# A change to a kernel

A Trainium2 kernel in raw Bass. Each change is traced through the code before it is run; then its result is given, and at the end why.

## The inputs

The reference program's inputs, by name, type and shape:

~~~text
x: float32 [64, 64, 512]
cond_2048: float32 [64, 512]
L0_cond_W_emb: float32 [512, 1024]
L0_cond_b_emb: float32 [1024]
L0_cond_g_norm: float32 [512]
L0_cond_W_qkv: float32 [512, 1536]
L0_cond_g_q: float32 [32]
L0_cond_g_k: float32 [32]
L0_cond_W_out: float32 [512, 512]
L2_cond_W_ih: float32 [512, 1536]
L2_cond_W_hh: float32 [512, 1536]
L2_cond_b_ih: float32 [1536]
L2_cond_b_hh: float32 [1536]
L3_cond_coupling: float32 [512, 512]
L3_cond_bias: float32 [512]
~~~

## The kernel

This version passes the check below. Parts that the changes do not touch are left out, as marked.

~~~python
from contextlib import ExitStack
import concourse.bass as bass
from concourse import mybir
ALU = mybir.AluOpType
ACT = mybir.ActivationFunctionType
AX = mybir.AxisListType
F32 = mybir.dt.float32
F16 = mybir.dt.float16
I32 = mybir.dt.int32
WS = 64.0
PART = 128
EPS = 1e-6
# ... lines 13 to 15 left out
HEADS = 16
# ... lines 17 to 34 left out
        self.n, self.half, self.u = n, half, u
        self.before = half - 1 if u == 0 else half
# ... lines 37 to 39 left out
def need(eng, sem, value):
    if isinstance(value, int) and value <= 0:
        return
    eng.wait_ge(sem, value)
def program(nc, x, x_turned, cond, cond_turned, vectors, gains, W_emb, W_qkv, W_out, W_ih, W_hh, coupling_turned, out, rows_dram, wih_dram):
    B, T, D = x.shape
    KC = D // PART
    G3 = W_ih.shape[1]
    DH = D // HEADS
    NPAIR = B // 2
    TOK = 2 * T
    assert TOK == PART and KC == 4 and B == 64 and T == 64
    with ExitStack() as ctx:
        def sb(name, shape, dt=F32, stack=ctx):
            return stack.enter_context(nc.sbuf_tensor(name, shape, dt))
        def sem(name, stack=ctx):
            return stack.enter_context(nc.semaphore(name))
        XR = sb("XR", [PART, KC, B, T])
        condT = sb("condT", [PART, KC, B])
        ident = sb("ident", [PART, PART])
        Wx = sb("Wx", [PART, 2, KC, G3], F16)
        later = dict(
            Wih=Wx, Whh=sb("Whh", [PART, 2, KC, G3], F16), Cp=sb("Cp", [PART, 2, KC, D], F16),
            seedRZ=sb("seedRZ", [PART, 2, KC, B]), seedN=sb("seedN", [PART, 2, KC, B]),
            biasF=sb("biasF", [PART, KC, B]), alphas=sb("alphas", [PART, 1]), pshift=sb("pshift", [PART, 1]))
# ... lines 65 to 71 stand in the diff
        x2_done, x2_first = sem("x2_done"), sem("x2_first")
        ts_ = sb("ts", [PART, 2, KC, B], F16)
        first4 = sb("first4", [PART, 4, KC, B])
        block = ctx.enter_context(nc.Block())
        with ExitStack() as s:
            attention_and_sampling(nc, ctx, s, block, banks, S, x2_done, x2_first, ts_, first4, XR, condT, ident, Wx, later, x, x_turned, cond, cond_turned,
                                   vectors, gains, W_emb, W_qkv, W_out, W_ih, W_hh, coupling_turned, rows_dram, wih_dram)
        with ExitStack() as s:
            recurrences(nc, ctx, s, block, banks, S, x2_done, x2_first, ts_, first4, XR, condT, later, out)
def attention_and_sampling(nc, sems, ctx, block, banks, S_, x2_done, x2_first, ts_, first4, XR, condT, ident, Wx, later, x, x_turned, cond, cond_turned,
                           vectors, gains, W_emb, W_qkv, W_out, W_ih, W_hh, coupling_turned, rows_dram, wih_dram):
    B, T, D = x.shape
    KC = D // PART
    G3 = W_ih.shape[1]
    DH = D // HEADS
    NP = B // 2
    N0, N1, N2, N3 = (Pair(NP - d, (NP - d) // 2, (NP - d) % 2) for d in (1, 2, 3, 4))
    FIRST2 = [Pair(n, 0, n) for n in range(2)]
    THIRD = Pair(2, 1, 0)
    Whh, Cp, Wih = later["Whh"], later["Cp"], later["Wih"]
    seedRZ, seedN, biasF, alphas, pshift = (later[n] for n in ("seedRZ", "seedN", "biasF", "alphas", "pshift"))
    Wqkv = Wx
    def sb(name, shape, dt=F32):
        return ctx.enter_context(nc.sbuf_tensor(name, shape, dt))
    def sem(name):
        return sems.enter_context(nc.semaphore(name))
# ... lines 98 to 109 left out
    sq = front[:, 5:7, :]
    xn = [front[:, 7 + u, :].bitcast(F16).rearrange("p (i c n) -> p i c n", i=2, c=KC) for u in range(2)]
    QK, X, QK_X = slice(0, 2 * HEADS), slice(2 * HEADS, 2 * HEADS + 1), slice(0, 2 * HEADS + 1)
    ss, ms, lm, rs, rt = (sb(n, [PART, 2 * HEADS + 1]) for n in ("ss", "ms", "lm", "rs", "rt"))
# ... lines 114 to 116 left out
    qkT = first4[:, :, :, :].rearrange("p a c b -> p (a c b)").bitcast(F16).rearrange("p (v i c n) -> p v i c n", i=2, v=2, c=KC)
    hs0 = first4[:, 0, :, :].rearrange("p c b -> p (c b)").bitcast(F16).rearrange("p (i c b) -> p i c b", i=2, c=KC)
    xs0, xs1 = (first4[:, k, :, :].rearrange("p c b -> p (c b)").bitcast(F16).rearrange("p (i n) -> p i n", i=2) for k in (1, 3))
    Q0 = first4[:, 2, :, :]
    S = sb("S", [PART, HEADS, T])
# ... lines 122 to 146 left out
    psA, psB, psQ, psO = (banks[n] for n in ("psA", "psB", "psQ", "psO"))
# ... lines 148 to 151 left out
    psE = psQ[:, 0, :].rearrange("p (m b) -> p m b", m=2 * KC)
# ... lines 153 to 167 left out
    def of_b(p, b):
        return XR[:, :, p.n * 2 + b, :]
    def of_pair(p):
        return XR[:, :, p.n * 2:p.n * 2 + 2, :]
    condT_in, vectors_in = sem("condT_in"), sem("vectors_in")
    wemb_in, wqkv_in = [sem(f"wemb_in{c}") for c in range(KC)], [sem(f"wqkv_in{k}") for k in range(2 * KC)]
    cond_hi, cond_lo, we_hi, we_lo, wt_done = (sem(n) for n in ("cond_hi", "cond_lo", "we_hi", "we_lo", "wt_done"))
    consts, grid_step, rows_ready, rows_out, w1_ready = (sem(n) for n in ("consts", "grid_step", "rows_ready", "rows_out", "w1_ready"))
    w1_T, emb_done = sem("w1_T"), sem("emb_done")
    wq_hi, wq_ready, w_scaled = (sem(n) for n in ("wq_hi", "wq_ready", "w_scaled"))
    wv_hi, wv_ready, mod_ready, gain_step = (sem(n) for n in ("wv_hi", "wv_ready", "mod_ready", "gain_step"))
    x_in = [sem(f"x_in{u}") for u in range(2)]
    xr_in = [sem(f"xr_in{u}") for u in range(4)]
    rows_in = [sem(f"rows_in{u}") for u in range(2)]
    um_first, us_first = sem("um_first"), sem("us_first")
    last_blank, x1_moved, last_moved = sem("last_blank"), sem("x1_moved"), sem("last_moved")
    ssx_done, ms_done, lm_done, guess_done, rs_step = (
        sem(n) for n in ("ssx_done", "ms_done", "lm_done", "guess_done", "rs_step"))
    rs_T, xr_done, xa_done, xb_done = sem("rs_T"), sem("xr_done"), sem("xa_done"), sem("xb_done")
# ... lines 187 to 197 stand in the diff
    cp_in, wo_in, wo_plus, wo_hi, wo_lo, cp_hi, cp_lo, wr_hi, wr_lo = (
        sem(n) for n in ("cp_in", "wo_in", "wo_plus", "wo_hi", "wo_lo", "cp_hi", "cp_lo", "wr_hi", "wr_lo"))
    wr_in = [sem(f"wr_in{k}") for k in range(2)]
    ph_done, pl_done, pt_in, exp_half = sem("ph_done"), sem("pl_done"), sem("pt_in"), sem("exp_half")
    wih_out = [sem(f"wih_out{u}") for u in range(2)]
# ... lines 203 to 329 left out
    def _(pool):
# ... lines 331 to 427 left out
        nc.gpsimd.tensor_tensor(hs0[:, 1, :, :], condT[:, :, :], hs0[:, 0, :, :], ALU.subtract).then_inc(S_["hs_ready"], 1)
# ... lines 429 to 439 left out
        pool.wait_ge(S_["xs_hi"], 1)
        nc.gpsimd.tensor_tensor(xs0[:, 1, :], XR[:, :, :, 0].rearrange("p c b -> p (c b)"), xs0[:, 0, :], ALU.subtract)\
            .then_inc(S_["xs_ready"], 1)
        pool.wait_ge(S_["xs_hi"], 2)
        nc.gpsimd.tensor_tensor(xs1[:, 1, :], XR[:, :, :, 1].rearrange("p c b -> p (c b)"), xs1[:, 0, :], ALU.subtract)\
            .then_inc(S_["xs_ready"], 1)
# ... lines 446 to 448 left out
    def _(act):
        def a(out, in_, f=ACT.Copy, **k):
            return nc.scalar.activation(out, in_, f, **k)
# ... lines 452 to 455 left out
        def squares_x(p):
            act.wait_ge(x_in[p.u], p.half * 16 + 16)
            need(act, ms_done, p.n)
            need(act, ssq_done, (p.n - 2) * 2)
            need(act, ssx_done, p.n)
            a(sq[:, 1, :], xtok[p.u][:, :], ACT.Square, scale=X_SCALE, accum_out=ss[:, X]).then_inc(ssx_done, 1)
        def high_qk(p, n):
            act.wait_ge(qn_done if n else q_gained, p.n * 2 + 2 if n else p.n + 1)
# ... lines 464 to 470 stand in the diff
                a(o, t, scale=gqk[:, 0:1]).then_inc(qk_hi, 1)
            else:
                a(o, t).then_inc(qk_hi, 1)
        def high_wr(k):
# ... lines 475 to 496 left out
        def squares_qk(p, n):
# ... lines 498 to 501 left out
            a(sq[:, n, :], psQ[:, n, :], ACT.Square).then_inc(sq_done, 1)
        def guess(k, cols):
            act.wait_ge(ms_done, k + 1)
            a(lm[:, cols], ms[:, cols], ACT.Ln).then_inc(lm_done, 1)
# ... lines 506 to 508 left out
        def high_v(p):
            act.wait_ge(qkv_done, p.n * 3 + 3)
            need(act, mix_done, p.n - 1)
            a(Vt[p.u][:, 0, :], psQ[:, 2, :]).then_inc(v_hi, 1)
        def high_halves(p, h):
            act.wait_ge(p_done, p.n * 2 + h + 1)
# ... lines 515 to 521 stand in the diff
            act.wait_ge(mn_done, p.n + 1)
            need(act, pl_done, p.n * 2)
            for s in range(lo, hi):
                e = a(S[:, s, :], psB[:, s // 8, s % 8 * T:(s % 8 + 1) * T], ACT.Exp, scale=-1.0, bias=mn[:, s:s + 1],
                      accum_out=den[:, s:s + 1])
# ... lines 527 to 537 left out
        def high_x1(p):
            x1 = x1_of(p)
            act.wait_ge(x1_done, p.n + 1)
            if p.n < N2.n:
# ... lines 542 to 643 left out
        act.wait_ge(S_["marked"], 2)
        a(psB[:, 0, :], seedRZ[:, :, :, :].rearrange("p v c b -> p (v c b)")).then_inc(S_["seeded_rz"], 1)
        a(psB[:, 1, :], seedN[:, :, :, :].rearrange("p v c b -> p (v c b)")).then_inc(S_["seeded_n"], 1)
# ... lines 647 to 655 left out
        a(th0, Q0, ACT.Tanh).then_inc(S_["th_done"], 1)
        high_x1(N0)
    @block.vector
    def _(dve):
        v = nc.vector
        STEPS = 3
        def low_qk(p, n):
            dve.wait_ge(qk_hi, p.n * 2 + n + 1)
            v.tensor_tensor(qkh[:, n, 1, :], psA[:, n, :], qkh[:, n, 0, :], ALU.subtract).then_inc(qk_low, 1)
        def low_qk_turned(p, n):
            dve.wait_ge(qk_hi, p.n * 2 + n + 1)
            need(dve, sc_done, p.n)
            t = psA[:, n, :].rearrange("p (c n) -> p c n", c=KC)
            if n == 0:
# ... lines 670 to 676 stand in the diff
            need(dve, xn_ready, p.n)
            v.tensor_tensor(xa[:, :, :, :].rearrange("p c b t -> p c (b t)"), of_pair(p).rearrange("p c b t -> p c (b t)"),
                            rsT.unsqueeze(1).broadcast_to([PART, KC, PART]), ALU.mult).then_inc(xr_done, 1)
        def build(p, b):
            dve.wait_ge(rows_in[b], p.n * 16 + 16)
# ... lines 682 to 694 left out
        def means(cols, qk, x):
# ... lines 696 to 699 left out
            v.tensor_scalar(ms[:, cols], ss[:, cols], 1.0 / DH, EPS * WS * WS, ALU.mult, ALU.add).then_inc(ms_done, 1)
        def newton(k, cols):
            m, r, t = ms[:, cols], rs[:, cols], rt[:, cols]
            dve.wait_ge(guess_done, k + 1)
            v.tensor_tensor(t, r, r, ALU.mult).then_inc(rs_step, 1)
            dve.wait_ge(rs_step, k * STEPS + 1)
            v.scalar_tensor_tensor(out=t, in0=t, scalar=-0.5, in1=m, op0=ALU.mult, op1=ALU.mult).then_inc(rs_step, 1)
            dve.wait_ge(rs_step, k * STEPS + 2)
            v.scalar_tensor_tensor(out=r, in0=t, scalar=1.5, in1=r, op0=ALU.add, op1=ALU.mult).then_inc(rs_step, 1)
        def sums_qk(p, n):
            dve.wait_ge(sq_done, p.n * 2 + n + 1)
            v.tensor_reduce(ss[:, n * HEADS:(n + 1) * HEADS], sq[:, n, :].rearrange("p (h d) -> p h d", d=DH), AX.X, ALU.add)\
                .then_inc(ssq_done, 1)
        def scale_qk(p):
            dve.wait_ge(rs_step, (p.n + 3) * STEPS)
            to = sq if p.n == NP - 1 else psA
            for n in range(2):
                v.tensor_tensor(to[:, n, :].rearrange("p (h d) -> p h d", d=DH), psQ[:, n, :].rearrange("p (h d) -> p h d", d=DH),
                                rs[:, n * HEADS:(n + 1) * HEADS].unsqueeze(2).broadcast_to([PART, HEADS, DH]), ALU.mult)\
                    .then_inc(qn_done, 1)
                if n == 0 and p.n < NP - 1:
                    dve.wait_ge(qn_done, p.n * 2 + 1)
                    v.tensor_tensor(psA[:, 0, :], psA[:, 0, :], gain_row[:, :], ALU.mult).then_inc(q_gained, 1)
        def low_v(p):
            dve.wait_ge(v_hi, p.n + 1)
            v.tensor_tensor(Vt[p.u][:, 1, :], psQ[:, 2, :], Vt[p.u][:, 0, :], ALU.subtract).then_inc(v_ready, 1)
        def low_p(p, h):
            dve.wait_ge(pt_hi, (p.n - N1.n) * 2 + h + 1)
# ... lines 728 to 741 stand in the diff
                            mn[:, :].unsqueeze(2).broadcast_to([PART, HEADS, T]), ALU.subtract).then_inc(sub_done, 1)
        def sum_p(p):
            dve.wait_ge(exp_done, p.n + 1)
            v.tensor_reduce(den[:, :], S[:, :, :], AX.X, ALU.add).then_inc(den_done, 1)
            dve.wait_ge(den_done, short(p))
# ... lines 747 to 753 left out
        def weigh(p, b, ts):
            return v.tensor_tensor(um[b][:, :, :, ts].rearrange("p c v t -> p (c v) t"),
                                   psL[b][:, :, :, ts].rearrange("p c v t -> p (c v) t"),
                                   WT[:, :, :, bass.ds(p.n * 2 + b, 1)].rearrange("p c v a -> p (c v) a")
                                   .broadcast_to([PART, 2 * KC, ts.stop - ts.start]), ALU.mult)
# ... lines 759 to 767 left out
        def low_o(p):
            dve.wait_ge(o_hi, p.n + 1)
            v.tensor_tensor(oT[:, 1, :, :], psO[:, :, :], oT[:, 0, :, :], ALU.subtract).then_inc(o_ready, 1)
        def residual(p):
            dve.wait_ge(proj_done, p.n + 1)
            r = of_pair(p).rearrange("p c b t -> p c (b t)")
            v.scalar_tensor_tensor(out=r, in0=psO[:, :, :], scalar=1.0 / (WS * WS), in1=r,
                                   op0=ALU.mult, op1=ALU.add).then_inc(x1_done, 1)
        def low_wq(k):
            dve.wait_ge(wq_hi, k + 1 if k < 2 * KC else k - 1)
            v.scalar_tensor_tensor(out=wq_piece(k, 1), in0=wq32_piece(k), scalar=WS, in1=wq_piece(k, 0),
                                   op0=ALU.mult, op1=ALU.subtract).then_inc(wq_ready, 1)
        def low_we(c):
            dve.wait_ge(we_hi, c + 1)
            v.scalar_tensor_tensor(out=We[1][:, c, :], in0=we32[c], scalar=WS, in1=We[0][:, c, :],
                                   op0=ALU.mult, op1=ALU.subtract).then_inc(we_lo, 1)
# ... lines 784 to 809 left out
        def grid_rows():
# ... lines 811 to 813 left out
            for c in range(2):
                last = v.tensor_scalar(i0h[:, c, :], i0, 1.0, float(-c * PART), ALU.mult, ALU.add)
# ... lines 816 to 981 left out
        build(N2, 1)
        residual(N1)
        weigh_taps(N2, 0)
        low_o(N0)
        build(N1, 0)
        weigh_taps(N2, 1)
# ... lines 988 to 993 left out
        dve.wait_ge(S_["th_done"], 1)
        v.tensor_tensor(ts_[:, 1, :, :], th0, ts_[:, 0, :, :], ALU.subtract).then_inc(S_["ts_ready"], 1)
# ... lines 996 to 998 left out
    def _(pe):
        mm = nc.tensor.matmul
        TERMS = ((0, 0), (0, 1), (1, 0))
        def turn_qk(p):
            pe.wait_ge(qn_done, p.n * 2 + 2)
            pe.wait_ge(qk_low, p.n * 2)
# ... lines 1005 to 1011 stand in the diff
            if n == 0:
                need(pe, qn_done, p.n * 2 - 1)
                need(pe, um_done, p.n * 2 - 7)
            elif n == 1:
# ... lines 1016 to 1021 left out
            for c in chunks:
# ... lines 1023 to 1025 left out
                    pe.wait_ge(wq_ready, n * KC + c + 1 - (2 if n == 2 else 0))
                for t, (i, j) in enumerate(TERMS):
                    last = mm(psQ[:, n, :], xn[p.u][:, i, c, :], Wqkv[:, j, c, n * D:(n + 1) * D],
                              start=(c == 0 and t == 0), stop=(c == KC - 1 and t == 2))
            if chunks[-1] == KC - 1:
# ... lines 1031 to 1046 stand in the diff
            pe.wait_ge(xr_done, late)
            need(pe, exp_done, p.n)
            for c in range(4):
                for b in range(2):
                    for t, (i, j) in enumerate(TERMS):
                        for r in range(4):
                            rows_ = slice(r * DH, (r + 1) * DH)
                            last = mm(psB[(r % 2) * T:(r % 2 + 1) * T, r // 2, (c * 2 + b) * T:(c * 2 + b + 1) * T],
                                      qkT[rows_, 0, i, c, b * T:(b + 1) * T], qkT[rows_, 1, j, c, b * T:(b + 1) * T],
                                      start=(t == 0), stop=(t == 2))
            last.then_inc(sc_done, 1)
        def sample(p, b):
            pe.wait_ge(e_built, p.n * 2 + b + 1)
            if p.n in (N2.n, N0.n):
                pe.wait_ge(last_moved, 48 if p.n == N2.n else 96)
            else:
                pe.wait_ge(x1_moved, min(p.n + 1, N2.n + 1) * 48)
# ... lines 1064 to 1067 left out
            for m in range(KC):
                for c in range(KC):
                    for i in range(2):
                        last = mm(o[:, m, :, :], E_of(p, b)[:, c, m * PART:(m + 1) * PART], x1_of(p)[:, :, i, c, b, :],
                                  start=(c == 0 and i == 0), stop=(c == KC - 1 and i == 1))
            last.then_inc(samp_done, 1)
        def sample_last(b, tap):
# ... lines 1075 to 1080 left out
            for m in range(KC):
                for c in range(KC):
                    for i in range(2):
                        last = mm(psL[b][:, m, tap, :], E_of(N0, b)[:, c, m * PART:(m + 1) * PART], x1_of(N0)[:, tap, i, c, b, :],
                                  start=(c == 0 and i == 0), stop=(c == KC - 1 and i == 1))
            if tap:
                last.then_inc(samp_done, 1)
        def mix(p, b):
            if b == 0:
# ... lines 1090 to 1096 stand in the diff
                pe.wait_ge(mix0_done, p.n + 1)
            rows_ = slice(b * T, (b + 1) * T)
            for c in range(KC):
                for t, (i, k) in enumerate(TERMS):
                    for r in range(4):
                        h = 4 * c + r
                        last = mm(psO[r * DH:(r + 1) * DH, c, b * T:(b + 1) * T],
                                  Vt[p.u][rows_, i, h * DH:(h + 1) * DH],
                                  PT[rows_, r // 2, k, c, (r % 2) * T:(r % 2 + 1) * T], start=(t == 0), stop=(t == 2))
            last.then_inc(mix_done if b else mix0_done, 1)
        def proj(p):
# ... lines 1108 to 1110 left out
            for m in range(KC):
                for c in range(KC):
                    for t, (i, j) in enumerate(TERMS):
                        last = mm(psO[:, m, :], Wo[:, i, c, m * PART:(m + 1) * PART], oT[:, j, c, :],
                                  start=(c == 0 and t == 0), stop=(c == KC - 1 and t == 2))
            last.then_inc(proj_done, 1)
# ... lines 1117 to 1121 left out
        def embed(c):
            for term in TERMS[0:2], TERMS[2:3]:
                pe.wait_ge(we_lo if term[0][0] else we_hi, c + 1)
                for m in range(2 * KC):
                    for i, j in term:
                        last = mm(psE[:, m, :], We[i][:, c, m * PART:(m + 1) * PART], cond16[:, j, c, :],
                                  start=(c == 0 and m == 0 and (i, j) == (0, 0)), stop=(c == KC - 1 and i == 1), skip_group_check=True)
            return last
        def turn_w1():
            pe.wait_ge(w1_ready, 1)
            pe.wait_ge(v_ready, 3)
            for c in range(KC):
                last = nc.tensor.transpose(psW[:, c, :], w1[:, c * PART:(c + 1) * PART], ident[0:B, 0:B])
            last.then_inc(w1_T, 1)
        def cell_from_condition(part):
            psRZ, psN = (psB[:, n, :].rearrange("p (v c b) -> p v c b", v=2, c=KC) for n in range(2))
# ... lines 1138 to 1141 left out
            for g in range(part * KC, (part + 1) * KC):
                o = psRZ[:, part, g % KC, :] if part < 2 else psN[:, 0, g % KC, :]
                for c in range(KC):
                    for i, j in TERMS:
                        last = mm(o, Whh[:, i, c, g * PART:(g + 1) * PART], hs0[:, j, c, :], start=False, stop=False, skip_group_check=True)
            if part == 2:
                last.then_inc(S_["gn_done"], 1)
        def oscillators_from_condition():
            for i, j in TERMS:
                pe.wait_ge(S_["ts_ready"] if j else S_["ts_hi"], 1)
                for c in range(KC):
                    for m in range(KC):
                        last = mm(psF0[:, m, :], Cp[:, i, c, m * PART:(m + 1) * PART], ts_[:, j, c, :],
# ... lines 1155 to 1179 left out
        for c in range(KC):
            last = embed(c)
# ... lines 1182 to 1220 left out
def recurrences(nc, sems, ctx, block, banks, S, x2_done, x2_first, ts_, first4, XR, condT, later, out):
    B, T = condT.shape[2], out.shape[0]
    KC = condT.shape[1]
    D = KC * PART
    G3 = 3 * D
    GC = G3 // PART
    def sb(name, shape, dt=F32):
        return ctx.enter_context(nc.sbuf_tensor(name, shape, dt))
    def sem(name):
        return sems.enter_context(nc.semaphore(name))
    Wih, Whh, Cp, seedRZ, seedN, alphas, pshift = (
        later[n] for n in ("Wih", "Whh", "Cp", "seedRZ", "seedN", "alphas", "pshift"))
    biasF = later["biasF"]
    def two(name, shape, dt=F32):
        return [sb(f"{name}{u}", shape, dt) for u in range(2)]
    F = [PART, KC, B]
    hs, xs = (first4[:, k, :, :].rearrange("p c b -> p (c b)").bitcast(F16).rearrange("p (i c b) -> p i c b", i=2, c=KC) for k in range(2))
    P = first4[:, 3, :, :]
    xs1 = first4[:, 3, :, :].rearrange("p c b -> p (c b)").bitcast(F16).rearrange("p (i c b) -> p i c b", i=2, c=KC)
    rz = sb("rz", [PART, 2, KC, B])
    Hf, an, bn, dn, en = (sb(n, F) for n in ("Hf", "an", "bn", "dn", "en"))
    X3 = two("X3", F)
    X3b, V, W, Q4, Zp = (sb(n, F) for n in ("X3b", "V", "W", "Q4", "Zp"))
    Qs = [first4[:, 2, :, :], sb("Qs1", F)]
# ... lines 1245 to 1255 stand in the diff
    out_sent = [sem(f"out_sent{u}") for u in range(2)]
    def run(eng, first, step):
        first()
        for t in range(T):
            step(Pair(t, t // 2, t % 2))
    def has(t, d):
        return t.n + d < T
    def xr(n):
        return XR[:, :, :, n].rearrange("p c b -> p (c b)")
    def flat(ap):
        return ap.rearrange("p c b -> p (c b)")
    def both(ap):
        return ap.rearrange("p v c b -> p (v c b)")
    LAST_HALF = PART // 2
    @block.tensor
    def _(pe):
        mm = nc.tensor.matmul
        TERMS = ((0, 0), (0, 1), (1, 0))
        def gate_products(W_, src, part, gates):
            for g in gates:
                o = psRZ[:, g // KC, g % KC, :] if g < 2 * KC else psN[:, part, g - 2 * KC, :]
                for c in range(KC):
                    for i, j in TERMS:
                        last = mm(o, W_[:, i, c, g * PART:(g + 1) * PART], src[:, j, c, :], start=False, stop=False, skip_group_check=True)
            return last
        def gi_front(n):
            if n == 0:
                pe.wait_ge(S["wih_in"], 6 * 16)
            pe.wait_ge(S["xs_ready"], n + 1)
            pe.wait_ge(S["seeded_rz"], n + 1)
            gate_products(Wih, xs1 if n == 1 else xs, 1, range(0, GC // 2))
        def gi_back(n):
# ... lines 1288 to 1293 stand in the diff
        def gh_back(n):
            gate_products(Whh, hs, 0, range(GC // 2, 2 * KC)).then_inc(S["rz_done"], 1)
            gate_products(Whh, hs, 0, range(2 * KC, GC)).then_inc(S["gn_done"], 1)
        def stage(t, s):
            pe.wait_ge(S["ts_hi"], t.n * 4 + s + 1)
            for c in range(KC):
                for m in range(KC):
                    for i in range(2):
                        mm(psF[:, s % 2, m, :], Cp[:, i, c, m * PART:(m + 1) * PART], ts_[:, 0, c, :],
                           start=(c == 0 and m == 0 and i == 0), stop=False, skip_group_check=True)
            pe.wait_ge(S["ts_ready"], t.n * 4 + s + 1)
            for c in range(KC):
                for m in range(KC):
                    last = mm(psF[:, s % 2, m, :], Cp[:, 0, c, m * PART:(m + 1) * PART], ts_[:, 1, c, :],
                              start=False, stop=(c == KC - 1), skip_group_check=True)
            last.then_inc(S["f_done"], 1)
        def first():
            gi_front(0)
            gate_products(Wih, xs, 1, range(GC // 2, 2 * KC)).then_inc(S["rz_done"], 1)
            gate_products(Wih, xs, 1, range(2 * KC, GC)).then_inc(S["gi_done"], 1)
            gi_front(1)
            gi_back(1)
# ... lines 1316 to 1327 stand in the diff
        def keep_clock(count):
            pe.wait_ge(S["sig_done"], T)
            for k in range(count):
                mm(psRZ[:, 0, 0, :], Whh[:, 0, 0, 0:PART], hs[:, 0, 0, :], start=True, stop=True)
        def last_steps(cell):
            t = Pair(T - 3, (T - 3) // 2, (T - 3) % 2)
# ... lines 1334 to 1346 stand in the diff
            gate_products(Whh, hs, 0, range(KC - 1, 2 * KC)).then_inc(S["rz_done"], 1)
            t = Pair(T - 2, (T - 2) // 2, (T - 2) % 2)
            stage(t, 0)
            gate_products(Whh, hs, 0, range(2 * KC, GC)).then_inc(S["gn_done"], 1)
# ... lines 1351 to 1363 left out
    def _(act):
        def a(out, in_, f=ACT.Copy, **k):
            return nc.scalar.activation(out, in_, f, **k)
        def high_xs(n):
            if n == 0:
                act.wait_ge(x2_done, B - 2)
                act.wait_ge(x2_first, 2)
            elif n == 2:
# ... lines 1372 to 1385 stand in the diff
            need(act, S["zd_done"], n)
            a(both(rz), both(psRZ), ACT.Sigmoid, scale=1.0 / WS).then_inc(S["sig_done"], 1)
        def tanh_n(n):
            act.wait_ge(S["bn_done"], n + 1)
            need(act, S["h_done"], n)
            a(nn, bn[:, :, :], ACT.Tanh, scale=1.0 / WS).then_inc(S["nn_done"], 1)
        def high_h(n):
            act.wait_ge(S["h_done"], n + 1)
            need(act, S["gn_done"], n + 1)
            a(hs[:, 0, :, :], Hf[:, :, :]).then_inc(S["hs_hi"], 1)
        def of_p(n):
            act.wait_ge(S["P_done"], n + 1)
            need(act, S["W_done"], n)
            a(Zp[:, :, :], P[:, :, :], ACT.Identity, scale=-BETA, bias=alphas[:, 0:1]).then_inc(S["Z_done"], 1)
            if n < T - 1:
                a(PA, P[:, :, :], ACT.Identity, scale=P_KEEP, bias=pshift[:, 0:1]).then_inc(S["PA_done"], 1)
# ... lines 1402 to 1404 left out
            else:
                act.wait_ge(S["Q_done"], t.n + 1)
            return (qs[s - 1] if s else Qs[t.u]), (2.0 if s == 3 else 1.0)
        def tanhs(t, s):
            q, k = state(t, s)
            a(ts_[:, 0, :, :], q[:, :, :], ACT.Tanh, scale=k).then_inc(S["ts_hi"], 1)
            need(act, S["ts_ready"], t.n * 4 + s)
            a(th, q[:, :, :], ACT.Tanh, scale=k).then_inc(S["th_done"], 1)
        def square(t, s):
            q, k = state(t, s)
            need(act, S["w_done"], t.n * 4 + s)
            a(sq, q[:, :, :], ACT.Square, scale=k).then_inc(S["sq_done"], 1)
        def first():
            high_xs(0)
            high_xs(1)
            square(Pair(0, 0, 0), 0)
            sigmoids(0)
            seed_rz(1)
            tanh_n(0)
# ... lines 1424 to 1431 stand in the diff
                tanhs(t, 0)
                square(t, 0)
            if has(t, 2):
                seed_rz(t.n + 2)
            a(Q4[:, :, :], Qs[t.u][:, :, :], ACT.Copy, scale=S_Q).then_inc(S["Q4_done"], 1)
            if has(t, 1) and not has(t, 2):
                sigmoids(t.n + 1)
            tanhs(t, 1)
            square(t, 1)
            if has(t, 2):
                tanh_n(t.n + 1)
            elif has(t, 1):
# ... lines 1444 to 1455 stand in the diff
                of_p(t.n + 1)
        run(act, first, step)
        act.wait_ge(S["ob_done"], T)
        act.dma_start(out[T - 1, LAST_HALF:PART, :], flat(ob[(T - 1) % 2][LAST_HALF:PART, :, :])).then_inc(out_sent[(T - 1) % 2], 16)
    @block.vector
    def _(dve):
        v = nc.vector
        def stt(out, in0, scalar, in1, op1=ALU.add):
            return v.scalar_tensor_tensor(out=flat(out), in0=flat(in0), scalar=scalar, in1=flat(in1), op0=ALU.mult, op1=op1)
        def gate_a(n):
            dve.wait_ge(S["sig_done"], n + 1)
# ... lines 1467 to 1477 stand in the diff
            v.tensor_tensor(dn[:, :, :], old[:, :, :], nn, ALU.subtract).then_inc(S["d_done"], 1)
        def new_h(n):
            dve.wait_ge(S["zd_done"], n + 1)
            need(dve, S["X3_done"], n)
            need(dve, S["hs_ready"], n + 1)
            v.tensor_tensor(Hf[:, :, :], nn, en[:, :, :], ALU.add).then_inc(S["h_done"], 1)
        def low_t(t, s):
            dve.wait_ge(S["th_done"], t.n * 4 + s + 1)
            v.tensor_tensor(ts_[:, 1, :, :], th, ts_[:, 0, :, :], ALU.subtract).then_inc(S["ts_ready"], 1)
        def cubic(t, s, q):
            dve.wait_ge(S["sq_done"], t.n * 4 + s + 1)
            v.scalar_tensor_tensor(out=flat(ws[:, :, :]), in0=flat(sq), scalar=-3.0 - (6 / DT if s == 3 else 0.0), in1=flat(q[:, :, :]),
                                   op0=ALU.add, op1=ALU.mult).then_inc(S["w_done"], 1)
        def rest(t, s, base, k=-HALF / 3):
            dve.wait_ge(S["w_done"], t.n * 4 + s + 1)
            stt(rs, ws, k, base).then_inc(S["r_done"], 1)
        def add_f(t, s, q, k=HALF / WS):
            dve.wait_ge(S["r_done"], t.n * 4 + s + 1)
            dve.wait_ge(S["f_done"], t.n * 4 + s + 1)
            return stt(q, psF[:, s % 2, :, :], k, rs)
# ... lines 1498 to 1571 left out
        def last_but_one(t):
            n, cell = t.n, t.n + 1
# ... lines 1574 to 1632 left out
        def last(t):
# ... lines 1634 to 1674 left out
            v.tensor_scalar(flat(SP), flat(SQ), CLAMP, None, ALU.min).then_inc(S["Q_done"], 1)
# ... lines 1676 to 1678 left out
            dve.wait_ge(out_sent[t.u], t.half * 16)
            v.scalar_tensor_tensor(out=flat(ob[t.u]), in0=flat(SP), scalar=-CLAMP, in1=flat(X3[t.u]),
                                   op0=ALU.max, op1=ALU.add).then_inc(S["ob_done"], 1)
# ... lines 1682 to 1684 left out
        last_but_one(Pair(T - 2, (T - 2) // 2, (T - 2) % 2))
        last(Pair(T - 1, (T - 1) // 2, (T - 1) % 2))
    @block.gpsimd
    def _(pool):
        def tt(out, in0, in1, op=ALU.add):
# ... lines 1690 to 1697 stand in the diff
        def stream(n, u):
            pool.wait_ge(S["h_done"], n + 1)
            need(pool, S["ob_done"], n - 1)
            need(pool, S["X3b_done"], n - 1)
            nc.gpsimd.tensor_tensor(flat(X3[u]), xr(n), flat(Hf), ALU.add).then_inc(S["X3_done"], 1)
# ... lines 1703 to 1706 left out
        def part_z(n):
            pool.wait_ge(S["sig_done"], n + 1)
            pool.wait_ge(S["d_done"], n + 1)
            need(pool, S["h_done"], n)
            tt(en, rz[:, 1, :, :], dn, ALU.mult).then_inc(S["zd_done"], 1)
        def less_p(n):
# ... lines 1713 to 1715 left out
            tt(V, X3b, P, ALU.subtract).then_inc(S["V_done"], 1)
# ... lines 1717 to 1723 left out
            need(pool, out_sent[u], n // 2 * 16)
            tt(ob[u], X3[u], Qs[1 - u]).then_inc(S["ob_done"], 1)
        def first():
            part_z(0)
            stream(0, 0)
# ... lines 1729 to 1734 stand in the diff
        def step(t):
            n, u = t.n, t.u
            drift(n, u)
            if not (isinstance(n, int) and n == 0):
                add_q(n - 1, 1 - u)
            if has(t, 1):
                part_z(n + 1)
# ... lines 1742 to 1749 stand in the diff
        run(pool, first, step)
    @block.sync
    def _(sp):
        def step(t):
            sp.wait_ge(S["ob_done"], t.n + 1)
            rows = LAST_HALF if t.n == T - 1 else PART
            sp.dma_start(out[t.n, 0:rows, :], flat(ob[t.u][0:rows, :, :])).then_inc(out_sent[t.u], 16)
# ... lines 1757 to 1759 left out
def kernel(**inputs):
# ... lines 1761 to 1765 left out
    B, T, D = x.shape
    KC = D // PART
    vectors = [inputs[n].reshape(-1, PART) for n in ("L0_cond_b_emb", "L0_cond_g_norm", "L2_cond_b_ih", "L2_cond_b_hh", "L3_cond_bias")]
    vectors += [np.tile(inputs[n], PART // inputs[n].shape[0]).reshape(1, PART) for n in ("L0_cond_g_q", "L0_cond_g_k")]
    laid_out = dict(
        x=x,
        x_turned=x.reshape(B // 2, 2, T, KC, PART).transpose(0, 4, 3, 1, 2).reshape(B // 2, PART, KC, 2 * T),
        cond=cond,
        cond_turned=cond.T.reshape(KC, PART, B).transpose(1, 0, 2),
# ... lines 1775 to 1789 left out
~~~

## The check

Each version is built for the chip and then run in the instruction-level simulator with its race detector on. The run must end, and the outputs must be finite and agree with the reference within bounds. A version can fail by a data race, a semaphore race, a deadlock, NaN or inf, wrong values, a read of memory that it has not written, or a refusal by the build. The simulator fills memory that was never written with NaN and refuses most reads of bytes that still belong to an earlier tile.

## Change 1, to the kernel above

~~~diff
--- before.py
+++ after.py
@@ -65,7 +65,7 @@
         banks = dict(
             psA=ctx.enter_context(nc.psum_tensor("psA", [PART, 2, D], F32)), psB=ctx.enter_context(nc.psum_tensor("psB", [PART, 2, D], F32)),
             psQ=ctx.enter_context(nc.psum_tensor("psQ", [PART, 3, D], F32)), psO=ctx.enter_context(nc.psum_tensor("psO", [PART, KC, PART], F32)))
-        names = ("wih_in marked seeded_rz seeded_n xs_hi xs_ready gi_done rz_done gn_done sig_done an_done bn_done nn_done d_done zd_done h_done "
+        names = ("wih_in marked seeded_rz seeded_n xs_hi xs_ready gi_done gx_done gx_kept rz_done gn_done sig_done an_done bn_done nn_done d_done zd_done h_done "
                  "hs_hi hs_ready X3_done X3b_done V_done W_done Z_done PA_done Q4_done E1_done E2_done T_done B3_done E3_done S_step P_step "
                  "th_done ts_hi ts_ready sq_done w_done r_done f_done q_done qp_done Q_done P_done ob_done")
         S = {n: sem("s_" + n) for n in names.split()}
@@ -187,11 +187,11 @@
     xn_hi, xn_ready = sem("xn_hi"), sem("xn_ready")
     qkv_done, sq_done, ssq_done, qn_done = sem("qkv_done"), sem("sq_done"), sem("ssq_done"), sem("qn_done")
     v_hi, v_ready = sem("v_hi"), sem("v_ready")
-    qk_T, qk_hi, qk_ready = sem("qk_T"), sem("qk_hi"), sem("qk_ready")
+    qk_hi = sem("qk_hi")
     q_gained, qk_low, qk_in = sem("q_gained"), sem("qk_low"), sem("qk_in")
     sc_done, mn_done, sub_done, exp_done, den_done, rden_done, p_done = (
         sem(n) for n in ("sc_done", "mn_done", "sub_done", "exp_done", "den_done", "rden_done", "p_done"))
-    p_T, pt_hi, pt_ready = sem("p_T"), sem("pt_hi"), sem("pt_ready")
+    end_turned, pt_hi, end_ready = sem("end_turned"), sem("pt_hi"), sem("end_ready")
     mix0_done, mix_done, o_hi, o_ready = sem("mix0_done"), sem("mix_done"), sem("o_hi"), sem("o_ready")
     proj_done, x1_done, x1_hi, x1_ready = sem("proj_done"), sem("x1_done"), sem("x1_hi"), sem("x1_ready")
     e_built, samp_done, um_done, us_done = (sem(n) for n in ("e_built", "samp_done", "um_done", "us_done"))
@@ -464,7 +464,7 @@
             need(act, qk_in, p.n * 32)
             a(qkh[:, n, 0, :], psA[:, n, :]).then_inc(qk_hi, 1)
         def high_qk_turned(p, n):
-            act.wait_ge(qk_T, 1)
+            act.wait_ge(end_turned, 1)
             need(act, sc_done, p.n)
             o, t = qkT[:, n, 0, :, :], psA[:, n, :].rearrange("p (c n) -> p c n", c=KC)
             if n == 0:
@@ -515,7 +515,7 @@
             need(act, pt_in, p.n * 32)
             a(halves[:, h, 0, :, :], S[:, 8 * h:8 * h + 8, :]).then_inc(ph_done, 1)
         def high_p(p, h):
-            act.wait_ge(p_T, p.n - N2.n)
+            act.wait_ge(end_turned, 1 + p.n - N2.n)
             need(act, mix_done, p.n)
             a(PT[:, h, 0, :, :], psA[:, h, :].rearrange("p (j n) -> p j n", n=PART)).then_inc(pt_hi, 1)
         def exps(p, lo, hi):
@@ -670,7 +670,7 @@
                 v.scalar_tensor_tensor(out=qkT[:, 0, 1, :, :], in0=t, scalar=gqk[:, 0:1],
                                        in1=qkT[:, 0, 0, :, :], op0=ALU.mult, op1=ALU.subtract)
             else:
-                v.tensor_tensor(qkT[:, 1, 1, :, :], t, qkT[:, 1, 0, :, :], ALU.subtract).then_inc(qk_ready, 1)
+                v.tensor_tensor(qkT[:, 1, 1, :, :], t, qkT[:, 1, 0, :, :], ALU.subtract).then_inc(end_ready, 1)
         def scale_x(p):
             dve.wait_ge(rs_T, p.n + 1)
             dve.wait_ge(xr_in[p.n % 4], p.n // 4 * 16 + 16)
@@ -728,14 +728,14 @@
             lo = v.tensor_tensor(PT[:, h, 1, :, :], psA[:, h, :].rearrange("p (j n) -> p j n", n=PART),
                                  PT[:, h, 0, :, :], ALU.subtract)
             if h == 1:
-                lo.then_inc(pt_ready, 1)
+                lo.then_inc(end_ready, 1)
         def least(p):
             dve.wait_ge(sc_done, p.n + 1)
             v.tensor_reduce(mn[:, :], psB[:, :, :].rearrange("p h (s k) -> p (h s) k", k=T), AX.X, ALU.min).then_inc(mn_done, 1)
         def subtract_least(p):
             dve.wait_ge(mn_done, p.n + 1)
             if p.n == N0.n:
-                dve.wait_ge(p_T, 1)
+                dve.wait_ge(end_turned, 2)
             else:
                 need(dve, pl_done, p.n * 2)
             v.tensor_tensor(S[:, :, :], psB[:, :, :].rearrange("p h (s k) -> p (h s) k", k=T),
@@ -1005,7 +1005,7 @@
             for n in range(2):
                 for c in range(KC):
                     last = nc.tensor.transpose(psA[:, n, c * PART:(c + 1) * PART], sq[:, n, c * PART:(c + 1) * PART], ident[:, :])
-            last.then_inc(qk_T, 1)
+            last.then_inc(end_turned, 1)
         def project(p, n, chunks=range(KC)):
             if n == 0:
                 pe.wait_ge(xn_ready, p.n + 1)
@@ -1031,16 +1031,16 @@
                 last.then_inc(qkv_done, 1)
         def turn_p(p):
             pe.wait_ge(p_done, p.n * 2 + 2)
-            pe.wait_ge(qk_ready, 1)
+            pe.wait_ge(end_ready, 1)
             if p.n == N0.n:
-                pe.wait_ge(pt_ready, 1)
+                pe.wait_ge(end_ready, 2)
             for j in range(HEADS // 2):
                 last = nc.tensor.transpose(psA[:, j // 4, j % 4 * PART:(j % 4 + 1) * PART],
                                            S[:, 2 * j:2 * j + 2, :].rearrange("p h k -> p (h k)"), ident[:, :])
-            last.then_inc(p_T, 1)
+            last.then_inc(end_turned, 1)
         def scores(p):
             if p.n == NP - 1:
-                pe.wait_ge(qk_ready, 1)
+                pe.wait_ge(end_ready, 1)
             else:
                 pe.wait_ge(qk_in, 32 * (p.n + 1))
             late = min(p.n + 3, NP)
@@ -1090,7 +1090,7 @@
                 if p.n <= N2.n:
                     pe.wait_ge(pt_in, 32 * (p.n + 1))
                 else:
-                    pe.wait_ge(pt_ready, p.n - N2.n)
+                    pe.wait_ge(end_ready, 1 + p.n - N2.n)
                 pe.wait_ge(v_ready, p.n + 1)
                 need(pe, x1_done, p.n)
             else:
@@ -1245,11 +1245,39 @@
     qs = [sb(f"qst{s}", F) for s in range(3)]
     ws, rs = sb("cub", F), sb("rest", F)
     ob = two("ob", F)
+    LEN = 4
+    CELLS = [[3], [4, 5], [6, 7]] + [list(range(n, n + LEN)) for n in range(8, 56, LEN)] + [[56, 57], [58, 59], [60], [61], [62]]
+    xg = [sb(f"xg{u}", [PART, 2, KC, LEN, B], F16) for u in range(2)]
+    gx = [sb(f"gx{u}", [PART, GC, LEN, B]) for u in range(2)]
+    GROUP = {n: g for g, cells in enumerate(CELLS) for n in cells}
+    STEPS_OF = [[0]] + [list(range(CELLS[g - 1][0] - 2, CELLS[g][0] - 2)) for g in range(1, len(CELLS))]
+    assert sorted(GROUP) == list(range(3, T - 1)) and sum(STEPS_OF, []) == list(range(T - 4))
+    def chunks_in(n):
+        for g, steps in enumerate(STEPS_OF):
+            if n in steps:
+                per = GC // len(steps)
+                return g, range(steps.index(n) * per, (steps.index(n) + 1) * per)
+        return None, range(0)
+    def turned_in(n):
+        for g, steps in enumerate(STEPS_OF):
+            if n in steps:
+                cells = CELLS[g + 1] if g + 1 < len(CELLS) else [T - 1]
+                return [c for k, c in enumerate(cells) if steps[k * len(steps) // len(cells)] == n]
+        return []
+    def place_of(n):
+        g = GROUP[n] if n < T - 1 else len(CELLS)
+        return g, (n - CELLS[g][0] if n < T - 1 else 0)
+    def xs_of(n):
+        if n < 3:
+            return xs1 if n == 1 else xs
+        g, k = place_of(n)
+        return xg[g % 2][:, :, :, k, :]
     def bank(name, k):
         return banks[name][:, k, :].rearrange("p (v c b) -> p v c b", v=2, c=KC)
-    psRZ, psN, psF, psT, psQ, psH, psE = (bank(*k) for k in (("psB", 0), ("psB", 1), ("psA", 0), ("psA", 1), ("psQ", 0), ("psQ", 1), ("psQ", 2)))
+    psRZ, psN, psF, psT, psH, psE = (bank(*k) for k in (("psB", 0), ("psB", 1), ("psA", 0), ("psA", 1), ("psQ", 1), ("psQ", 2)))
+    psX = banks["psQ"][:, 0, :].rearrange("p (v n) -> p v n", v=2)
     psS = banks["psO"][:, :, :].rearrange("p c n -> p (c n)").rearrange("p (v c b) -> p v c b", v=2, c=KC)
-    th, sq = psT[:, 0, :, :], psQ[:, 0, :, :]
+    th, sq = psT[:, 0, :, :], psT[:, 1, :, :]
     nn, PA = psH[:, 0, :, :], psH[:, 1, :, :]
     E1, E2 = psE[:, 0, :, :], psE[:, 1, :, :]
     SQ, SP = psS[:, 0, :, :], psS[:, 1, :, :]
@@ -1288,6 +1316,20 @@
             gate_products(Wih, xs1 if n == 1 else xs, 1, range(GC // 2, 2 * KC))
             pe.wait_ge(S["seeded_n"], n + 1)
             gate_products(Wih, xs1 if n == 1 else xs, 1, range(2 * KC, GC)).then_inc(S["gi_done"], 1)
+        def products_of_group(g, parts):
+            N = len(CELLS[g]) * B if parts else 0
+            for m, c in parts:
+                j = g * GC + m
+                if c == 0:
+                    if m == 0:
+                        pe.wait_ge(S["xs_ready"], CELLS[g][-1] + 1)
+                    need(pe, S["gx_kept"], j - 1)
+                for k, (i, jj) in enumerate(TERMS):
+                    last = mm(psX[:, j % 2, 0:N], Wih[:, i, c, m * PART:(m + 1) * PART],
+                              xg[g % 2][:, jj, c, :, :].rearrange("p t b -> p (t b)")[:, 0:N],
+                              start=(c == 0 and k == 0), stop=(c == KC - 1 and k == 2), skip_group_check=True)
+                if c == KC - 1:
+                    last.then_inc(S["gx_done"], 1)
         def gh_front(n):
             pe.wait_ge(S["hs_ready"], n + 1)
             gate_products(Whh, hs, 0, range(0, GC // 2))
@@ -1316,12 +1358,20 @@
             gh_front(1)
             gh_back(1)
         def step(t):
+            g, ms = chunks_in(t.n)
+            parts = [(m, c) for m in ms for c in range(KC)]
             if t.n:
                 stage(t, 0)
-            gi_front(t.n + 2)
+            if t.n == 0:
+                gi_front(2)
+            products_of_group(g, parts[:len(parts) // 2])
             stage(t, 1)
-            gi_back(t.n + 2)
+            if t.n == 0:
+                gi_back(2)
+            products_of_group(g, parts[len(parts) // 2:])
             stage(t, 2)
+            pe.wait_ge(S["seeded_rz"], t.n + 3)
+            pe.wait_ge(S["seeded_n"], t.n + 3)
             gh_front(t.n + 2)
             stage(t, 3)
             gh_back(t.n + 2)
@@ -1334,13 +1384,13 @@
             stage(t, 0)
             pe.wait_ge(S["xs_ready"], cell + 1)
             pe.wait_ge(S["seeded_rz"], cell + 1)
-            gate_products(Wih, xs, 1, range(0, KC + 1))
+            gate_products(Wih, xs_of(cell), 1, range(0, KC + 1))
             stage(t, 1)
-            gate_products(Wih, xs, 1, range(KC + 1, 2 * KC))
+            gate_products(Wih, xs_of(cell), 1, range(KC + 1, 2 * KC))
             pe.wait_ge(S["seeded_n"], cell + 1)
-            gate_products(Wih, xs, 1, range(2 * KC, 2 * KC + 2))
+            gate_products(Wih, xs_of(cell), 1, range(2 * KC, 2 * KC + 2))
             stage(t, 2)
-            gate_products(Wih, xs, 1, range(2 * KC + 2, GC)).then_inc(S["gi_done"], 1)
+            gate_products(Wih, xs_of(cell), 1, range(2 * KC + 2, GC)).then_inc(S["gi_done"], 1)
             pe.wait_ge(S["hs_ready"], cell + 1)
             gate_products(Whh, hs, 0, range(0, KC - 1))
             stage(t, 3)
@@ -1372,14 +1422,32 @@
                 act.wait_ge(x2_done, B)
                 act.wait_ge(S["gi_done"], 1)
             elif n > 2:
-                act.wait_ge(S["gi_done"], n)
-            a((xs1 if n == 1 else xs)[:, 0, :, :].rearrange("p c b -> p (c b)"), xr(n)).then_inc(S["xs_hi"], 1)
+                need(act, S["gx_done"], (place_of(n)[0] - 1) * GC)
+            a(xs_of(n)[:, 0, :, :], XR[:, :, :, n]).then_inc(S["xs_hi"], 1)
         def seed_rz(n):
             need(act, S["sig_done"], n)
-            a(both(psRZ), both(seedRZ)).then_inc(S["seeded_rz"], 1)
+            if n in GROUP:
+                g, k = place_of(n)
+                act.wait_ge(S["gx_kept"], (g + 1) * GC)
+                a(psRZ.rearrange("p v c b -> p (v c) b"), gx[g % 2][:, 0:2 * KC, k, :]).then_inc(S["seeded_rz"], 1)
+            else:
+                a(both(psRZ), both(seedRZ)).then_inc(S["seeded_rz"], 1)
         def seed_n(n):
             need(act, S["bn_done"], n)
-            a(both(psN), both(seedN)).then_inc(S["seeded_n"], 1)
+            if n in GROUP:
+                a(flat(psN[:, 0, :, :]), flat(seedN[:, 0, :, :])).then_inc(S["seeded_n"], 1)
+            else:
+                a(both(psN), both(seedN)).then_inc(S["seeded_n"], 1)
+        def keep(g, ms):
+            N = len(CELLS[g]) * B if ms else 0
+            for m in ms:
+                j = g * GC + m
+                act.wait_ge(S["gx_done"], j + 1)
+                if m == 0 and g > 1:
+                    act.wait_ge(S["bn_done"], CELLS[g - 2][-1] + 1)
+                    act.wait_ge(S["seeded_rz"], CELLS[g - 2][-1] + 1)
+                bias = seedRZ[:, m // KC, m % KC, 0:1] if m < 2 * KC else seedN[:, 1, m - 2 * KC, 0:1]
+                a(gx[g % 2][:, m, :, :].rearrange("p t b -> p (t b)")[:, 0:N], psX[:, j % 2, 0:N], ACT.Identity, bias=bias).then_inc(S["gx_kept"], 1)
         def sigmoids(n):
             act.wait_ge(S["rz_done"], n + 1)
             need(act, S["an_done"], n)
@@ -1424,8 +1492,11 @@
             seed_n(1)
             high_h(0)
             high_xs(2)
+            high_xs(3)
             of_p(0)
         def step(t):
+            g, ms = chunks_in(t.n)
+            half = len(ms) // 2
             if has(t, 2):
                 sigmoids(t.n + 1)
             if t.n:
@@ -1444,12 +1515,14 @@
                 tanh_n(t.n + 1)
             if has(t, 2):
                 seed_n(t.n + 2)
+            keep(g, ms[:half])
             tanhs(t, 2)
             if has(t, 2):
                 high_h(t.n + 1)
             square(t, 2)
-            if has(t, 3):
-                high_xs(t.n + 3)
+            keep(g, ms[half:])
+            for n in turned_in(t.n):
+                high_xs(n)
             tanhs(t, 3)
             square(t, 3)
             if has(t, 1):
@@ -1467,11 +1540,17 @@
             dve.wait_ge(S["gn_done"], n + 1)
             if n == 0:
                 dve.wait_ge(S["gi_done"], 1)
-            v.tensor_tensor(an[:, :, :], psN[:, 0, :, :], rz[:, 0, :, :], ALU.mult).then_inc(S["an_done"], 1)
+            to = psN[:, 1, :, :] if n in GROUP else an[:, :, :]
+            v.tensor_tensor(to, psN[:, 0, :, :], rz[:, 0, :, :], ALU.mult).then_inc(S["an_done"], 1)
         def gate_b(n):
             dve.wait_ge(S["an_done"], n + 1)
             need(dve, S["nn_done"], n)
-            v.tensor_tensor(bn[:, :, :], psN[:, 1, :, :], an[:, :, :], ALU.add).then_inc(S["bn_done"], 1)
+            if n in GROUP:
+                g, k = place_of(n)
+                dve.wait_ge(S["gx_kept"], (g + 1) * GC)
+                v.tensor_tensor(bn[:, :, :], psN[:, 1, :, :], gx[g % 2][:, 2 * KC:GC, k, :], ALU.add).then_inc(S["bn_done"], 1)
+            else:
+                v.tensor_tensor(bn[:, :, :], psN[:, 1, :, :], an[:, :, :], ALU.add).then_inc(S["bn_done"], 1)
         def apart(n, old):
             dve.wait_ge(S["nn_done"], n + 1)
             need(dve, S["zd_done"], n)
@@ -1690,8 +1769,7 @@
             return nc.gpsimd.tensor_tensor(flat(out), flat(in0), flat(in1), op)
         def low_xs(n):
             pool.wait_ge(S["xs_hi"], n + 1)
-            nc.gpsimd.tensor_tensor(xs[:, 1, :, :].rearrange("p c b -> p (c b)"), xr(n), xs[:, 0, :, :].rearrange("p c b -> p (c b)"),
-                            ALU.subtract).then_inc(S["xs_ready"], 1)
+            nc.gpsimd.tensor_tensor(xs_of(n)[:, 1, :, :], XR[:, :, :, n], xs_of(n)[:, 0, :, :], ALU.subtract).then_inc(S["xs_ready"], 1)
         def low_h(n, src):
             pool.wait_ge(S["hs_hi"], n + 1)
             tt(hs[:, 1, :, :], src, hs[:, 0, :, :], ALU.subtract).then_inc(S["hs_ready"], 1)
@@ -1729,6 +1807,7 @@
             low_h(1, Hf)
             with_bias(0, 0)
             low_xs(2)
+            low_xs(3)
             pool.wait_ge(S["gi_done"], 2)
             nc.gpsimd.tensor_copy(flat(P), flat(condT)).then_inc(S["P_done"], 1)
             less_p(0)
@@ -1742,8 +1821,8 @@
                 stream(n + 1, 1 - u)
             if has(t, 2):
                 low_h(n + 2, Hf)
-            if has(t, 3):
-                low_xs(n + 3)
+            for m in turned_in(n):
+                low_xs(m)
             if has(t, 1):
                 with_bias(n + 1, 1 - u)
                 less_p(n + 1)
~~~

### Trace

1. Hunks in order.
 - Names: adds `gx_done`, `gx_kept`.
 - Attention semaphores: `qk_T`/`p_T` become `end_turned`; `qk_ready`/`pt_ready` become `end_ready`.
 - Waits in `high_qk_turned`, `high_p`, `low_qk_turned`, `low_p`, `subtract_least`, `turn_qk`, `turn_p`, `scores`, `mix` are renumbered.
 - Recurrence: adds `xg` (2 fp16 tiles), `gx` (2 fp32 tiles), the `CELLS` schedule, and `psX` in psQ bank 0; `sq` moves to `psT[:, 1]`.
 - PE: `products_of_group`; `step` loses `gi_front`/`gi_back` after t=0.
 - ACT: `high_xs`, `seed_rz`, `seed_n`, `keep`, step order.
 - DVE: `gate_a`, `gate_b`.
 - Pool: `low_xs`, its place in the step.

2. Merged semaphores. All `end_turned` increments are on PE: `turn_qk`=1, `turn_p(N1)`=2, `turn_p(N0)`=3. `turn_p` first waits `end_ready` 1, so the order holds. `high_p` waits 1+1=2 for N1 and 3 for N0, and `subtract_least(N0)` waits 2. `end_ready` comes only from DVE: q/k low is 1, `low_p` N1 is 2, N0 is 3. `mix` waits 2 and 3. Each threshold names one increment. Two semaphores go and two come, so the count is unchanged.

3. Space. `xg`: 2*4*4*64*2 B = 4096 each. `gx`: 12*4*64*4 = 12288 each. That adds 32768 B. Long-lived tiles (XR 65536, Wx and Whh 49152, Cp 8192, the small ones) come to about 134.7 KB, the recurrence tiles to about 22.5 KB, so the total is near 190 KB against about 208 KiB. It fits.

4. New tiles lie over attention's dead tiles. The first write of `xg[0]` is `high_xs(3)`, after `high_xs(2)` with `act.wait_ge(x2_done, B)` on the same queue. The increments of `x2_done` are left out; the final sampled rows are what its name and use show. `gx` is written later still, behind `gx_done`.

5. Schedule. `CELLS` has 20 groups: [3], [4,5], [6,7], twelve of four, then [56,57], [58,59], [60], [61], [62]. Steps per group: [0], [1], [2,3], [4,5], [6..9], ..., [50..53], [54,55], [56,57], [58], [59]. `per` is 12, 12, 6, 6, 3, ..., 6, 6, 12, 12; the two asserts hold. Cell 63 goes to `xg[0]`, k=0, turned in step 59.

6. Is `xg` overwritten early? Group g+1 is written in group g's steps with need `gx_done` of g*12, which covers group g-1, the previous reader of that slot. For cell 63 the need is 228, groups 0 to 18. The low halves follow `xs_hi`. PE waits `CELLS[g][-1]+1` on `xs_ready`; order of n rises by one throughout, so the count is exact.

7. `gx` reuse. `keep(g)` at m=0 waits `bn_done` and `seeded_rz` for the last cell of g-2. At step 6 (g=4) that is cell 7 = t+1, already passed by `tanh_n(7)` and an earlier `seed_rz`. No cycle there. Reads: `seed_rz(3)` at step 1 needs `gx_kept` 12, all made in step 0; at step 6 cell 8 needs 48, made by step 5; at step 60 cell 62 needs 240, made in step 59. `gate_b` waits the same value.

8. Can PE and ACT lock over `psX`? Chunk j needs `gx_kept` j-1, two slots. In step 1 the first half is six chunks before `stage(t, 1)`, so chunk 2 of it needs `keep`, which ACT reaches after `tanh_n(2)` and `seed_n(3)`, thus after `gate_b(2)`. A cycle would exist if DVE put `gate_b` behind `add_f(t, 1)`; those DVE lines are left out, so it stays open. In the second half `keep` follows `high_h(t+1)` and `square(t, 2)`. The passing order already forces `new_h` before `add_f(t, 2)`, since `add_f` needs `w_done`, which needs that square. `square(t, 2)` itself needs only `stage(t, 1)`, issued earlier. That half runs.

9. Accumulation flags. At `per`=3 the 12 parts split at 6, inside chunk 1 at c=2; only stage products in psA bank 0 come between, and one `psX` group is open at a time. `start` clears bits in psQ bank 0 alone, not data, and the other half is already complete. In the recurrence psB gets no `start` before `keep_clock`, so its bits stay set and PE adds onto the ACT seeds.

10. Values. `gx` = products + bias column 0, the part `seedRZ`/`seedN[:,1]` held before, assuming equal columns over b; the filling lines are left out, and the operands are bias vectors. `gate_a` puts psN[:,0]*r into `psN[:, 1]`, `gate_b` adds the SBUF `gx`: one PSUM input each, fp32 writes. The overwrite of `psN[:, 1]` follows `gn_done`, which follows `seeded_n` and so `bn_done`. Cell 63 is outside `GROUP`, is seeded in both halves and uses its own products. Removed waits in `gi_front`/`gi_back` come back as `seeded_rz`/`seeded_n` t+3 before `gh_front`.

11. `gi_done` now ends at 4. Printed waits ask 1, 1 and 2; unseen lines may wait more, which cannot be settled.

12. Banks. `th` and `sq` now share psA bank 1: ACT squares while DVE's `low_t` may read `th`. The halves of `psX` likewise let PE write one half while ACT reads the other. The Trainium skill's PSUM page says two engines on one bank and quadrant collide whatever the columns. Bytes are disjoint, but nothing printed orders either pair. Does the passing code already share a bank this way? `psF[:, s % 2]` and `nn`/`PA` split banks by halves, but the printed lines do not prove an overlap there.

13. Weighing. Byte order, counts, slots, shapes and arithmetic close. Two doubts remain: a detector that works by bank would report `th`/`sq` first, and an unseen DVE order could lock step 1 or a neighbour. The riskiest new byte access is `keep` overwriting `gx`, closed by `act.wait_ge(S["bn_done"], CELLS[g - 2][-1] + 1)`. The forecast leans to a pass, with a bank conflict as the leading alternative.

Verdict before the run: it passes the check (chance of passing: 57 in 100).

### Result

The version failed with a data race.

~~~text
PsumBankConflict: PSUM bank conflict (core 0): DVE READ(psA) and the earlier Activation WRITE(psA) both use PSUM bank 1, partitions 0-31, and nothing orders them: the earlier instruction is Activation instruction #954 and engine DVE is only synchronized with Activation instructions through #953.
Prior Instruction I-43732 : ACT Activation wait:S[s_w_done]>=1 out=[dt.float32@psA_set+768:[[1024, 128], [1, 256]]] in=[dt.float32@qst0_set:[[256, 128], [1, 256]], 0, 1, 0] func=ActivationFunctionType.Square  update:S[s_sq_done]++1
Current Instruction I-47425 : DVE TensorTensor wait:S[s_th_done]>=2 out=[dt.float16@ts_set+256:[[512, 128], [1, 256]]] in=[dt.float32@psA_set+512:[[1024, 128], [1, 256]], dt.float16@ts_set:[[512, 128], [1, 256]]] op=AluOpType.subtract  update:S[s_ts_ready]++1
~~~

## Trying a fix

Step 12 found it: the ACT `Square` writes `psA_set+768` (`sq`) while DVE, synchronized only through #953, reads `psA_set+512` (`th`), bank 1. `th` needs storage outside that bank; the `psX` halves need each keep ordered before the next chunk.

~~~diff
--- before.py
+++ after.py
@@ -1278,5 +1278,5 @@
     psX = banks["psQ"][:, 0, :].rearrange("p (v n) -> p v n", v=2)
     psS = banks["psO"][:, :, :].rearrange("p c n -> p (c n)").rearrange("p (v c b) -> p v c b", v=2, c=KC)
-    th, sq = psT[:, 0, :, :], psT[:, 1, :, :]
+    th, sq = sb("thf", F)[:, :, :], psT[:, 1, :, :]
     nn, PA = psH[:, 0, :, :], psH[:, 1, :, :]
     E1, E2 = psE[:, 0, :, :], psE[:, 1, :, :]
@@ -1324,5 +1324,5 @@
                     if m == 0:
                         pe.wait_ge(S["xs_ready"], CELLS[g][-1] + 1)
-                    need(pe, S["gx_kept"], j - 1)
+                    need(pe, S["gx_kept"], j)
                 for k, (i, jj) in enumerate(TERMS):
                     last = mm(psX[:, j % 2, 0:N], Wih[:, i, c, m * PART:(m + 1) * PART],
~~~

`th` in SBUF costs 1024 bytes; its first printed write follows `high_xs(2)`, and `ts_ready` guards reuse. `sq` alone stays in the bank, ordered by `sq_done` and `w_done`. Waiting for `gx_kept` at `j` orders every `psX` read before the next write. The twelve-chunk steps already made PE wait for `keep` in each half, so this adds little deadlock risk. The unseen DVE order and unseen `gi_done` waits remain the main doubts, so a pass is somewhat likelier than not. Chance of passing: 66 in 100.

The patched version passed the check.

The run confirms the patch in the simulator, not on a chip; it cures the fault. Moving `th` removes the shared bank, and `need(pe, S["gx_kept"], j)` orders the `psX` halves, a hunk that no run tested alone. That wait gives up the overlap of PE's next chunk with ACT's `keep`, so alternating on `j % 2` buys nothing. Whether an unprinted `th0` lies beside `sq` stays open.

## Why change 1 failed

The deciding rule is that two engines must be ordered on one PSUM bank and quadrant even where their bytes are disjoint; it is in the message and in the Trainium skill's PSUM page. Separate banks protected `th` and `sq` before the change.

A chip could give wrong results. The PSUM page reports that overlapping ScalarE and VectorE accesses to one bank and quadrant raise `PSUM_COLLISION` and that colliding reads mostly get wrong data; a write that collides only with a read, as here, landed intact. This was not run on a chip here.

The trace in hindsight. Step 12 reached the fault, and step 13 then reduced it to "a detector that works by bank" and forecast a pass. It left room for disjoint bytes to be enough, though step 12 had cited the bank rule; the result counts a PSUM bank conflict as a data race. Running `tanhs(t, 1)`, `square(t, 1)` and `low_t` with numbers would have settled it: the square has no `ts_ready` wait, and at `t.n` 0 `low_t` asks only `th_done` 2. Step 1 is wrong in a detail that did not decide the result: the diff changes only the increments in `low_qk_turned`, `low_p` and `turn_qk`, and no wait there.

The second pair of step 12, the two halves of `psX`, still shares a bank in the patched version. There PE's chunk `j` waits for `gx_kept` `j`, so every earlier chunk has been read before PE writes. Step 8's open doubt about a lock in step 1 is settled for the patched version: it ran to the end although PE waits for `keep` at each chunk after the first.

To carry over. When a PSUM scratch tile moves into another tile's bank, list every pair of engines on the same quadrant of that bank and find the wait that orders each pair, in both directions, even where the bytes are disjoint. A semaphore raised by one ACT write says nothing about the next ACT write on the same queue.
